# A change to a kernel

A Trainium2 kernel in raw Bass. Each change is traced through the code before it is run; then its result is given, and at the end why.

## The inputs

From the reference program:

~~~python
kernel_name = 'mk_adaln_d1_jaxref_r2_58bae6'
_drawn_inputs = setup_inputs
def setup_inputs(seed: int=0):
    np.random.seed(seed)
    _w = jnp.asarray
    def _L0_attn_setup():
        import jax, jax.numpy as jnp
        import numpy as np
        B, T, D, H = (4, 512, 512, 16)
        key = jax.random.key(seed)
        ks = jax.random.split(key, 7)
        x = jax.random.normal(ks[0], (B, T, D), dtype=jnp.float32)
        scale = 0.02
        Wq = jax.random.normal(ks[1], (D, D), dtype=jnp.float32) * scale
        Wk = jax.random.normal(ks[2], (D, D), dtype=jnp.float32) * scale
        Wv = jax.random.normal(ks[3], (D, D), dtype=jnp.float32) * scale
        bq = jax.random.normal(ks[4], (D,), dtype=jnp.float32) * scale
        bk = jax.random.normal(ks[5], (D,), dtype=jnp.float32) * scale
        bv = jax.random.normal(ks[6], (D,), dtype=jnp.float32) * scale
        temperature = jnp.ones((H, 1, 1), dtype=jnp.float32)
        return {'x': x, 'Wq': Wq, 'bq': bq, 'Wk': Wk, 'bk': bk, 'Wv': Wv, 'bv': bv, 'temperature': temperature}
    _L0_attn_in = _L0_attn_setup()
    def _L0_ffn_setup():
        import jax, jax.numpy as jnp
        import numpy as np
        CAPACITY_FACTOR = 0.5
        key = jax.random.key(seed)
        ks = jax.random.split(key, 5)
        B, S, D, F = (4, 2048, 512, 2048)
        scale_in = 1.0 / np.sqrt(D)
        scale_ff = 1.0 / np.sqrt(F)
        return {'hidden_states': jax.random.normal(ks[0], (B, S, D), dtype=jnp.float32), 'w_router': jax.random.normal(ks[1], (D,), dtype=jnp.float32) * scale_in, 'W1': jax.random.normal(ks[2], (D, F), dtype=jnp.float32) * scale_in, 'b1': jnp.zeros((F,), dtype=jnp.float32), 'W2': jax.random.normal(ks[3], (F, D), dtype=jnp.float32) * scale_ff, 'b2': jnp.zeros((D,), dtype=jnp.float32)}
    _L0_ffn_in = _L0_ffn_setup()
    _L0_c = _w((lambda *s: np.random.randn(*s).astype(np.float32) * 0.05)(8, 512))
    _L0_wmod = _w((lambda *s: np.random.randn(*s).astype(np.float32) * 0.05)(512, 6 * 512) * 512 ** (-0.5))
    _d = {'L0_attn_x': _L0_attn_in['x'], 'L0_attn_Wq': _L0_attn_in['Wq'], 'L0_attn_bq': _L0_attn_in['bq'], 'L0_attn_Wk': _L0_attn_in['Wk'], 'L0_attn_bk': _L0_attn_in['bk'], 'L0_attn_Wv': _L0_attn_in['Wv'], 'L0_attn_bv': _L0_attn_in['bv'], 'L0_attn_temperature': _L0_attn_in['temperature'], 'L0_ffn_w_router': _L0_ffn_in['w_router'], 'L0_ffn_W1': _L0_ffn_in['W1'], 'L0_ffn_b1': _L0_ffn_in['b1'], 'L0_ffn_W2': _L0_ffn_in['W2'], 'L0_ffn_b2': _L0_ffn_in['b2'], 'L0_c': _L0_c, 'L0_wmod': _L0_wmod}
    _x0 = _d['L0_attn_x']
    _d['L0_attn_x'] = jax.random.normal(jax.random.fold_in(jax.random.key(seed), 1), (8, 1024, 512), dtype=_x0.dtype)
    del _x0
    return _d
def setup_inputs(seed=0):
    import zlib
    import numpy as np
    out = dict(_drawn_inputs(seed))
    spreads = {'L0_attn_temperature': (1.0, 0.6), 'L0_ffn_b1': (0.0, 0.8), 'L0_ffn_b2': (0.0, 0.711)}
    factors = {'L0_attn_Wq': 6.634,
     'L0_attn_bq': 8.0,
     'L0_attn_Wk': 7.442,
     'L0_attn_bk': 8.0,
     'L0_attn_Wv': 7.631,
     'L0_attn_bv': 8.0}
    for name, (base, spread) in spreads.items():
        noise = np.random.default_rng([zlib.crc32(name.encode()), seed]).standard_normal(out[name].shape)
        drawn = base * np.exp(spread * noise) if base else spread * noise
        out[name] = jnp.asarray(drawn.astype(out[name].dtype))
    for name, factor in factors.items():
        out[name] = (out[name] * factor).astype(out[name].dtype)
    return out
~~~

## The kernel

This version passes the check below. Parts that the changes do not touch are left out, as marked.

~~~python
from contextlib import ExitStack
import concourse.bass as bass
from concourse import mybir
P = 128
B, T, D = 8, 1024, 512
H = 16
DH = D // H
F = 2048
KEEP = T // 2
CC = D // P
FC = F // P
HG = P // DH
TG = HG * DH * 2
SUBS = 2
PAIRS = SUBS * (T // P)
GB = T // TG
NG = B * GB
NQ = T // P
WS = 64.0
# ... lines 20 to 24 left out
TB = T // P
KT = KEEP // P
# ... lines 27 to 30 left out
F16 = mybir.dt.float16
# ... lines 32 to 34 left out
class Ranks:
    def __init__(self, nc, ctx):
        def sb(name, shape, dt=F32):
            return ctx.enter_context(nc.sbuf_tensor(name, shape, dt))
        def sem(name):
            return ctx.enter_context(nc.semaphore(name))
# ... lines 41 to 50 left out
        self.before = sb("before", [P, TB])
# ... lines 52 to 61 left out
        self.s_slot = sem("s_slot")
# ... lines 63 to 82 left out
def find_slots(nc, dve, r, tokens_b, count):
# ... lines 84 to 88 left out
    nc.vector.tensor_scalar(r.drop[:], r.rank[:], float(KEEP), BIG, ALU.is_ge, ALU.mult).then_inc(r.s_rank, 1)
    dve.wait_ge(r.s_rank, count(RANK_STEPS, 3))
    nc.vector.tensor_copy(r.tok8[:], tokens_b)
    nc.vector.scalar_tensor_tensor(out=r.slot[:], in0=r.rank[:], scalar=r.first[:, 0:1], in1=r.drop[:],
                                   op0=ALU.add, op1=ALU.add).then_inc(r.s_slot, 1)
    nc.vector.tensor_scalar(r.first[:], r.first[:], float(KEEP), None, ALU.add).then_inc(r.s_rank, 1)
    dve.wait_ge(r.s_rank, count(RANK_STEPS, 4))
def store_kept(nc, r, sel_rows, tiles):
    for t in tiles:
        nc.gpsimd.indirect_dma_start(sel_rows, bass.IndirectOffsetOnAxis(r.slot[:, t:t + 1], 0), r.tok8[:, t, :], None,
                                     bounds_check=B * KEEP - 1, oob_is_err=False).then_inc(r.s_sel, 16)
def block_phases(nc, x, w_qkv, b_qkv, temperature, w_router, w_ffn, c, w_mod, out, h_rows, mod_rows, first_rows, sel_rows, score_rows, r):
# ... lines 101 to 109 left out
    with ExitStack() as ctx:
        def sb(name, shape, dt):
            return ctx.enter_context(nc.sbuf_tensor(name, shape, dt))
        def pb(name, shape):
            return ctx.enter_context(nc.psum_tensor(name, shape, F32))
        def sem(name):
            return ctx.enter_context(nc.semaphore(name))
# ... lines 117 to 131 left out
        rows = sb("rows", [P, 4, D], F32)
# ... lines 133 to 146 left out
        stacks = [room2[:, 0:S_LEN].rearrange("p (k h n) -> p k h n", k=2, h=HG), sb("stacks1", [P, 2, HG, 2 * D], F16)]
        qT = [sb(f"qT{i}", [P, CC, 2 * P], F32) for i in range(2)]
        qn = sb("qn", [P, 2, 2, 2, DH], F32)
        probs = sb("probs", [P, PROBS, T], F32)
# ... lines 151 to 157 stand in the diff
        nmean2 = sb("nmean2", [P, SUBS], F32)
        rstd2 = sb("rstd2", [P, SUBS], F32)
        hbuf = sb("hbuf", [P, 2, SUBS, D], F32)
        base = sb("base", [P, 2, SUBS, D], F32)
        dot_out = sb("dot_out", [P, 2, D], BF16)
        c_sb = x2[0][0:B, 0]
# ... lines 164 to 167 left out
        mod_b = base[:, 0, 0]
        sign, size = hbuf[0:2 * DH, 0, 0], hbuf[0:2 * DH, 0, 1]
# ... lines 170 to 172 left out
        w1_16 = room1[:].rearrange("p (z c n) -> p z c n", z=2, c=CC)
        w2_16 = room2[:].rearrange("p (z f n) -> p z f n", z=2, f=FC)
        stage = room3
        b1_col = sb("b1_col", [P, FC], F32)
        warm2 = sb("warm2", [P, 1], F32)
        kept = sb("kept", [P, 2, KT, 2], F32)
        kept_i = sb("kept_i", [P, 2, KT], I32)
        f_lo0 = sb("f_lo0", [P, CC, KEEP], F16)
        mod_x = f_lo0[:].rearrange("p c n -> p (c n)").bitcast(F32).rearrange("p (j n) -> p j n", j=2)
        f_hi0 = qT[0][:].rearrange("p c n -> p (c n)").bitcast(F16).rearrange("p (c n) -> p c n", c=CC)
# ... lines 183 to 185 left out
        hs = [k_bias[:], late[:, 2 * CC * KEEP:].bitcast(F32).rearrange("p (k n) -> p k n", k=KT)]
        spare = probs[:].rearrange("p u (i n) -> p (u i) n", n=D)
        bs = [spare[:, KT * i:KT * (i + 1), :] for i in range(2)]
        g32 = spare[:, 8:10, :]
        g16 = spare[:, 10:13, :].bitcast(F16).rearrange("p i (a n) -> p i a n", a=2)
# ... lines 191 to 198 stand in the diff
        s_stage = [sem(f"s_stage{i}") for i in range(8)]
        s_b = sem("s_b")
# ... lines 201 to 206 stand in the diff
        s_ids = sem("s_ids")
        s_gh = [sem(f"s_gh{i}") for i in range(2)]
        s_gbs = [sem(f"s_gbs{i}") for i in range(2)]
# ... lines 210 to 235 left out
        s_wb = [sem(f"s_wb{i}") for i in range(CC)]
        s_x = [sem(f"s_x{i}") for i in range(4)]
        s_ga = sem("s_ga")
# ... lines 239 to 241 left out
        s_st = [sem(f"s_st{i}") for i in range(2)]
# ... lines 243 to 291 left out
        acc_free = sem("acc_free")
# ... lines 293 to 300 left out
        post_done = sem("post_done")
        block = ctx.enter_context(nc.Block())
        wa_stage = stacks[1][:].rearrange("p k h n -> p (k h n)").bitcast(F32).rearrange("p (c n) -> p c n", c=CC)
        wb_stage = [probs[:, 2 * cc:2 * cc + 2, :].rearrange("p a n -> p (a n)") for cc in range(CC)]
# ... lines 305 to 344 left out
        def _(sp):
            for i in range(2):
                sp.sem_inc(s_st[i], 16)
# ... lines 348 to 355 left out
            for cc in range(CC):
                sp.dma_start(wa_stage[:, cc], w_mod[cc * P:(cc + 1) * P, 0:2 * D]).then_inc(s_wa[cc], 16)
            stage_w(0, Wk)
            sp.dma_start(bk_stage, bk.partition_broadcast(P)).then_inc(s_bk, 16)
            sp.dma_start(temp_all[:], temperature.rearrange("h a b -> (h a b)").partition_broadcast(P)).then_inc(s_bk, 16)
# ... lines 361 to 363 left out
            sp.dma_start(v_bias[:], bv.partition_broadcast(P)).then_inc(s_in, 16)
# ... lines 365 to 370 left out
            sp.dma_start(router_row[:], w_router.partition_broadcast(P)).then_inc(s_rt, 16)
            def load_first_rows(b):
                for j in range(2):
                    sp.dma_start(mod_x[:, j, :], first_rows[b, j].partition_broadcast(P)).then_inc(s_mx, 16)
# ... lines 375 to 392 left out
            def store_rows(n, par):
                for h2 in range(2):
                    for t in range(2):
                        at = DH * (2 * t + h2)
                        sp.dma_start(h_g[n, h2, t], hbuf[at:at + DH, par]).then_inc(s_st[par], 16)
                        sp.dma_start(out_g[n, h2, t], base[at:at + DH, par]).then_inc(s_st[par], 16)
# ... lines 399 to 405 left out
            def store_modulation():
                sp.wait_ge(s_modv, 1)
                for i, (_, row) in enumerate(LATE_MODS):
                    sp.dma_start(mod_rows[:, row], mod_b[DH * i:DH * i + B]).then_inc(s_modst, 16)
                with nc.allow_non_contiguous_dma(reason="2048 biases, once"):
                    sp.dma_start(b1_col[:], b1.rearrange("(f p) -> p f", p=P)).then_inc(s_b, 16)
                sp.wait_ge(s_modst, 4 * 16)
            def number(e):
                return e if isinstance(e, int) else sp.snap(e)
            def store_scores(k):
                with nc.allow_non_contiguous_dma(reason="4 byte scores, a few thousand in all"):
                    sp.dma_start(score_rows[k].rearrange("(t p) -> p t", p=P), scores[:, bass.ds(k * TB + AHEAD, TB)]).then_inc(s_sc, 16)
            def load_scores(bat):
                sp.dma_start(r.srow[:], score_rows[bat].partition_broadcast(P)).then_inc(r.s_srow, 16)
            def load_kept(n):
                with nc.allow_non_contiguous_dma(reason="number and weight of 512 tokens"):
                    sp.wait_ge(r.s_sel, 16 * TB * (n + 1))
                    sp.dma_start(kept[:, n % 2], sel_b[n]).then_inc(s_kept[n % 2], 16)
            def load_weights(j):
# ... lines 425 to 427 left out
                else:
                    src = W2[k * 4 * P:(k + 1) * 4 * P, :].rearrange("(k p) n -> p k n", p=P)
# ... lines 430 to 445 stand in the diff
                    if last and g == GB - 2:
                        sp.wait_ge(s_ht, NG)
                        load_weights(0)
                    if last and g == GB - 1:
                        sp.wait_ge(r.s_slot, 1)
# ... lines 451 to 455 left out
                        sp.wait_ge(s_xm, 2 * (b * GB + g + 1))
                        load_first_rows(b + 1)
# ... lines 458 to 463 stand in the diff
                    else:
                        replicate((g + 1) % 2, 0, b * GB * 4 + 4 * (g + 1) + 2)
# ... lines 466 to 468 left out
                    if not (last and g == GB - 1):
                        sp.wait_ge(post_done, b * GB + g + 1)
                        store_rows(before[g], (g + 1) % 2)
                    if g == 0:
                        for j in range(1, 4):
                            sp.dma_start(rows[:, j, :], mod_rows[b, j].partition_broadcast(P)).then_inc(s_rows, 16)
# ... lines 475 to 481 left out
            sp.dma_start(b2_row, b2.partition_broadcast(P)).then_inc(s_b, 16)
            sp.dma_start(gb_row[:, 0], mod_rows[0, 3].partition_broadcast(P)).then_inc(s_gb[0], 16)
            for j in range(4, 7):
                load_weights(j)
            def transpose_rows(n):
                sp.wait_ge(rows_hi_done, n - 1)
                sp.wait_ge(ff1_pe, nth(n - 1, FC, 0))
                for a, half in enumerate((rows_hi, rows_lo)):
                    if a == 1:
# ... lines 491 to 502 stand in the diff
                    store_scores(B - 1)
                    sp.wait_ge(s_sc, 16 * (B + 1))
# ... lines 505 to 508 left out
                if n + 1 < B:
                    if n >= 1:
                        sp.wait_ge(s_gbb2, n)
                    sp.dma_start(gb_row[:, (n + 1) % 2], mod_rows[n + 1, 3].partition_broadcast(P)).then_inc(s_gb[(n + 1) % 2], 16)
                if n >= 1 and n + 1 < B:
                    transpose_rows(n + 1)
            for i in range(2):
                sp.wait_ge(s_st[i], 128 * (NG // 2 + i) + 16)
                sp.wait_ge(s_out[i], 16 * KT * B // 2)
# ... lines 518 to 520 left out
        def _(pe):
# ... lines 522 to 581 left out
            def late_modulation(cc):
                pe.wait_ge(s_wb[cc], 16)
# ... lines 584 to 600 left out
            pe.wait_ge(acc_free, 1)
# ... lines 602 to 613 left out
            def transpose_kept(n, cc, dst):
                if cc == 0:
                    pe.wait_ge(s_gh[n % 2], 16 * KT * (n // 2 + 1))
# ... lines 617 to 619 left out
            def body(b, last):
                for g in range(GB):
# ... lines 622 to 624 left out
                    end = last and g == GB - 1
# ... lines 626 to 681 left out
            def ff1(n, f):
# ... lines 683 to 686 left out
                if n == 0 and f % 4 == 0:
                    pe.wait_ge(w_lo, 2 * (f // 4) + 1)
                terms = [(cc, a, z) for cc in range(CC) for z, a in ((0, 0), (0, 1), (1, 0))]
                for t, (cc, a, z) in enumerate(terms):
                    if f == 0 and t % 3 == 0 and n < FIRST_BY_DMA:
                        pe.wait_ge(ft_lo, nth(n, CC, cc + 1))
                    if f == 0 and t == 0 and n >= FIRST_BY_DMA:
                        pe.wait_ge(s_ft, 16 * 2 * KT * (n - 1))
# ... lines 695 to 697 left out
            def ff2_of(n, f, kts=range(KT)):
                if n == 0 and f % 4 == 0:
                    pe.wait_ge(w_lo, 2 * (f // 4) + 2)
                pe.wait_ge(g_split, nth(n, FC, f + 1))
                for kt in kts:
                    if n and f == 0:
                        pe.wait_ge(acc_out, nth(n - 1, KT, kt + 1))
# ... lines 705 to 709 left out
            for n in ORDER:
                for f in range(FC):
# ... lines 712 to 717 left out
                    if n == 0 and 0 <= cc < CC:
                        if cc == 1:
                            pe.wait_ge(acc_free, 2 * NG + 1)
# ... lines 721 to 727 left out
        def _(act):
# ... lines 729 to 735 left out
            def evac_kv(g, kk, count, free, src=pj[:]):
# ... lines 737 to 739 left out
                nc.scalar.activation(kv32[kk % 2][:], src, ACT.Identity,
                                     scale=tempw_col[:, g:g + 1] if kk < 2 else 1.0 / WS).then_inc(kv_evac, 1)
# ... lines 742 to 750 left out
            def evac_q(par, s, count, src=pj[:]):
                act.wait_ge(q_pe, count)
                for ci in range(2):
                    cc = 2 * s + ci
                    a = nc.scalar.activation(qT[par][:, cc, :], src[:, ci * 2 * P:(ci + 1) * 2 * P], ACT.Identity,
                                             bias=bq_col[:, cc:cc + 1], scale=1.0 / WS)
# ... lines 757 to 769 left out
                part = slice(DH * hq, DH * (hq + 1))
                a = nc.scalar.activation(temp_col[part], temp_all[part].rearrange("p (g q) -> p q g", q=HG)[:, hq], ACT.Identity)
# ... lines 772 to 779 stand in the diff
            for kk in range(2, 4):
                act.wait_ge(kv_evac, kk + 1)
                act.wait_ge(v_hi, kk - 1)
                nc.scalar.activation(v16[:, 0, (kk - 2) * D:(kk - 1) * D], first32[kk - 1], ACT.Identity).then_inc(v_hi, 1)
# ... lines 784 to 789 stand in the diff
            act.wait_ge(s_ht, 1)
            evac_t(sc[:, 2, :], 2).then_inc(t_evac, 1)
            nc.scalar.activation(warm[:], warm[:], ACT.Identity).then_inc(slot_free, SLOTS - 1)
            def high_part(j):
                k = j // 2
                act.wait_ge(s_stage[j], 16)
                if j % 2 == 0:
                    dst = w1_16[:, 0, :, k * D:(k + 1) * D]
                else:
                    dst = w2_16[:, 0, 4 * k:4 * (k + 1), :]
                nc.scalar.activation(dst, stage[:, j % 2], ACT.Identity, scale=WS).then_inc(w_hi, 1)
# ... lines 801 to 803 left out
            def body(b, last):
                for g in range(GB):
                    n4 = b * (GB * 4) + 4 * (g + 1)
                    n2 = b * (GB * 2) + 2 * (g + 1)
                    end = last and g == GB - 1
                    for p in range(PAIRS):
# ... lines 810 to 814 left out
                        if p < 12 and p % 3 == 2 and not end:
                            evac_kv((g + 1) % GB, p // 3, n4 + p // 3 + 1, n4 + p // 3 - 1)
                        if (p == 13 or p == 15) and not end:
                            evac_q((g + 1) % 2, (p - 13) // 2, n2 + (p - 13) // 2 + 1)
                        if last and g == 1 and p == 2:
                            act.wait_ge(s_dot, 2 * (NG - 3) + 1)
                            nc.scalar.activation(r.e_neg[:, 0:LAST * TB], scores[:, AHEAD:AHEAD + LAST * TB], ACT.Exp, scale=-1.0).then_inc(s_exps, 1)
                        if end and p == 3:
# ... lines 823 to 826 left out
                        if end and p == 11:
                            high_part(1)
                        if end and p - 1 in KEPT_AT:
# ... lines 830 to 836 left out
            nc.scalar.activation(warm2[:], warm2[:], ACT.Gelu_apprx_tanh)
            act.wait_ge(s_b, 16)
# ... lines 839 to 845 stand in the diff
            HIGH_AT = {2: 3, 4: 4, 6: 5, 7: 6, 9: 7}
            for n in ORDER:
                for f in range(FC):
# ... lines 849 to 852 left out
                    nc.scalar.activation(g32[:, f % 2, :], ff[f % 2], ACT.Gelu_apprx_tanh, bias=b1_col[:, f:f + 1],
                                         scale=1.0 / WS).then_inc(gelu_done, 1)
                    if n == 0 and f in HIGH_AT:
                        high_part(HIGH_AT[f])
                    if n == 0 and f == 14:
                        act.wait_ge(s_dot, 2 * NG + 3)
                        nc.scalar.activation(r.e_neg[:, LAST * TB:], scores[:, AHEAD + LAST * TB:], ACT.Exp, scale=-1.0).then_inc(s_exps, 1)
# ... lines 860 to 865 left out
        def _(dve):
# ... lines 867 to 878 left out
            nc.vector.memset(acc[:], 0.0).then_inc(acc_free, 1)
# ... lines 880 to 884 left out
            nc.vector.tensor_tensor(cT[:, :, 0:B], pj[:, 0:CC * B].rearrange("p (c b) -> p c b", c=CC), c_exp[:], ALU.mult).then_inc(s_ctc, 1)
            def wait_alone(s, count):
                dve.wait_ge(s, count)
                dve.sem_inc(s_idle, 1)
# ... lines 889 to 906 left out
            def split_w(k, w16):
                dve.wait_ge(s_w[k], 16)
                nc.vector.tensor_scalar(w16[:, 0], w_stage[k], WS, None, ALU.mult).then_inc(s_wsplit, 1)
                dve.wait_ge(s_wsplit, 2 * k + 1)
                nc.vector.scalar_tensor_tensor(out=w16[:, 1], in0=w_stage[k], scalar=WS, in1=w16[:, 0],
                                               op0=ALU.mult, op1=ALU.subtract).then_inc(s_wsplit, 1)
            split_w(0, wk16)
            dve.wait_ge(s_temp, 1)
            nc.vector.tensor_scalar(tempw_col[:], temp_col[:], 1.0 / WS, None, ALU.mult).then_inc(s_bias, 1)
# ... lines 916 to 924 left out
            def first_piece(kk):
# ... lines 926 to 930 left out
                nc.vector.scalar_tensor_tensor(out=raw, in0=kv_first[kk], scalar=scale, in1=row,
                                               op0=ALU.mult, op1=ALU.add).then_inc(kv_evac, 1)
# ... lines 933 to 935 left out
            def first_low(kk):
                dst = (k16, v16)[kk // 2][:, :, (kk % 2) * D:(kk % 2 + 1) * D]
                dve.wait_ge(v_hi, kk)
                nc.vector.tensor_tensor(dst[:, 1], first32[kk - 1], dst[:, 0], ALU.subtract).then_inc(first_split, 1)
# ... lines 940 to 943 left out
            nc.vector.scalar_tensor_tensor(out=wq16[:, 1], in0=w_stage[2], scalar=WS, in1=wq16[:, 0],
                                           op0=ALU.mult, op1=ALU.subtract).then_inc(s_wsplit, 1)
# ... lines 946 to 958 left out
            def clamp_gates(step):
                gates = mod_b[0:2 * DH]
                if step == 0:
                    dve.wait_ge(s_modc, 1)
                    nc.vector.tensor_scalar(sign, gates, 0.0, 2.0, ALU.is_ge, ALU.mult).then_inc(s_v, 1)
                    nc.vector.scalar_tensor_tensor(out=size, in0=gates, scalar=-1.0, in1=gates, op0=ALU.mult, op1=ALU.max).then_inc(s_v, 1)
                else:
# ... lines 966 to 968 left out
                    nc.vector.scalar_tensor_tensor(out=gates, in0=size, scalar=GATE_MIN, in1=sign,
                                                   op0=ALU.max, op1=ALU.mult).then_inc(s_modv, 1)
# ... lines 971 to 974 left out
            def gated(b, g, s):
                dve.wait_ge(pv_done, pair_no(b, g, s * NQ + NQ - 1) + LAG)
                if g == 0 and s == 0:
                    dve.wait_ge(s_ga, b * 16 + 16)
                nc.vector.tensor_tensor(x2[g % 2][:, s, :], acc[:], rows[:, 0, :], ALU.mult).then_inc(acc_free, 1)
            def stats_of_x2(b, g, s):
                dve.wait_ge(x2_done, b * GB + g + 1)
                nc.vector.bn_stats(stats2[:, s, :], x2[(g + 1) % 2][:, s, :]).then_inc(s_bn2, 1)
# ... lines 983 to 987 left out
            def q_over_sums(b, g, quad):
# ... lines 989 to 996 left out
                nc.vector.tensor_tensor(
                    qn[:, par], qT[g % 2][:, i % CC:i % CC + 2, at:at + 2 * DH].rearrange("p c (h j) -> p c h j", j=DH),
                    rinv[:, par, :].rearrange("p (c h) -> p c h", c=2).unsqueeze(3).broadcast_to([P, 2, 2, DH]),
                    ALU.mult).then_inc(qn_done, 1)
# ... lines 1001 to 1007 left out
            def weights(part, count):
                dve.wait_ge(s_exps, count)
                nc.vector.tensor_scalar(r.e_neg[:, part], r.e_neg[:, part], 1.0, None, ALU.add).then_inc(s_tok, 1)
                dve.wait_ge(s_tok, 2 * count)
                nc.vector.reciprocal(r.tokens[:, part, 1], r.e_neg[:, part]).then_inc(s_tok, 1)
            def low_part(j):
                k = j // 2
                dve.wait_ge(w_hi, j + 1)
                if j % 2 == 0:
                    hi, lo = (w1_16[:, z, :, k * D:(k + 1) * D] for z in range(2))
                else:
                    hi, lo = (w2_16[:, z, 4 * k:4 * (k + 1), :] for z in range(2))
                nc.vector.scalar_tensor_tensor(out=lo, in0=stage[:, j % 2], scalar=WS, in1=hi, op0=ALU.mult,
                                               op1=ALU.subtract).then_inc(w_lo, 1)
# ... lines 1022 to 1024 left out
            def kept_low(n, cc, src):
                dve.wait_ge(ft_hi, nth(n, CC, cc + 1))
                nc.vector.tensor_tensor(fT16[n % 2][1][:, cc, :], src, fT16[n % 2][0][:, cc, :], ALU.subtract).then_inc(ft_lo, 1)
            def rows_low(n):
                dve.wait_ge(rows_hi_done, n - 1)
                if n > FIRST_BY_DMA:
                    dve.wait_ge(s_ft, 16 * 2 * KT * (n - 2))
                nc.vector.tensor_tensor(rows_lo, hs[n % 2], rows_hi, ALU.subtract).then_inc(rows_lo_done, 1)
            def rank_first(n):
                if n == 0:
                    nc.vector.tensor_copy(r.s8[:], scores[:, AHEAD:AHEAD + TB]).then_inc(s_s8, 1)
# ... lines 1036 to 1039 left out
            def body(b, last):
                for g in range(GB):
                    load = not (last and g >= GB - 3)
                    end = last and g == GB - 1
                    for p in range(PAIRS):
# ... lines 1045 to 1053 left out
                        if p == 11:
                            if end:
                                dve.wait_ge(post_done, NG - 1)
# ... lines 1057 to 1066 left out
                        if (p == 5 or p == 7) and not end:
                            stats_of_x2(b, g, (p - 5) // 2)
                        if p == 7 and not end:
                            aggregate2(b, g)
                        if (p == 9 or p == 13) and load:
                            if p == 9:
                                dve.wait_ge(s_xhat, b * GB + g + 3)
# ... lines 1074 to 1080 stand in the diff
                            rank_first(b * GB + g - RANK_FROM)
                        if last and g == 1 and p == 12:
                            weights(slice(0, LAST * TB), 1)
# ... lines 1084 to 1098 stand in the diff
                    return nth(n, per, off)
                if t == 0:
                    nc.vector.tensor_copy(r.s8[:], scores[:, n * TB + AHEAD:(n + 1) * TB + AHEAD]).then_inc(s_s8, 1)
# ... lines 1102 to 1105 left out
                count_ties(nc, dve, r, t, count)
                if t == TB - 1:
                    find_slots(nc, dve, r, r.tokens[:, n * TB:(n + 1) * TB, :], count)
# ... lines 1109 to 1117 stand in the diff
                    nc.vector.tensor_scalar(y[par][:, kt, :], gb_row[:, par], kept[:, par, kt, 1:2], None, ALU.mult).then_inc(y_gates, 1)
                dve.wait_ge(s_gbb2, n + 1)
                dve.wait_ge(s_gbs[par], 16 * KT * (n // 2 + 1))
                for kt in range(KT):
                    nc.vector.scalar_tensor_tensor(out=bs[par][:, kt, :], in0=gb_b2[:], scalar=kept[:, par, kt, 1:2],
                                                   in1=bs[par][:, kt, :], op0=ALU.mult, op1=ALU.add).then_inc(y_base, 1)
            def update_scaled(n, kt):
                par = n % 2
                dve.wait_ge(ff2_pe, nth(n, KT, kt + 1))
                dve.wait_ge(y_gates, nth(n, KT, kt + 1))
                nc.vector.scalar_tensor_tensor(out=y[par][:, kt, :], in0=ff2[kt], scalar=1.0 / WS, in1=y[par][:, kt, :],
                                               op0=ALU.mult, op1=ALU.mult).then_inc(acc_out, 1)
            def update_added(n, kt):
                par = n % 2
                dve.wait_ge(acc_out, nth(n, KT, kt + 1))
                dve.wait_ge(y_base, nth(n, KT, kt + 1))
# ... lines 1134 to 1136 left out
            for n in ORDER:
                for f in range(FC):
# ... lines 1139 to 1142 left out
                    nc.vector.tensor_tensor(g16[:, q % 3, 1, :], g32[:, f % 2, :], g16[:, q % 3, 0, :], ALU.subtract).then_inc(g_split, 1)
                    if n and f == 1:
                        for kt in range(KT):
                            update_scaled(n - 1, kt)
                        for kt in range(KT):
                            update_added(n - 1, kt)
# ... lines 1149 to 1159 stand in the diff
                            aggregate2(B, 0)
                        for t in TILES_AT.get(f, ()):
                            count_tile(1, t)
                        if f in LOW_AT and f > 2:
                            low_part(LOW_AT[f])
# ... lines 1165 to 1174 left out
                        if f == FC - 1:
                            weights(slice(LAST * TB, B * TB), 2)
# ... lines 1177 to 1193 left out
        def _(pool):
# ... lines 1195 to 1214 left out
            def wait_alone(s, count):
                pool.wait_ge(s, count)
                pool.sem_inc(s_idle, 1)
# ... lines 1218 to 1227 left out
            def split_hT(par, count, evacuated):
                wait_alone(*evacuated)
                nc.gpsimd.tensor_scalar(hT16[par][:, 0], hT32[:], 1.0, 1.0, ALU.mult, ALU.mult).then_inc(s_hi, 1)
                pool.wait_ge(s_hi, count)
                nc.gpsimd.tensor_tensor(hT16[par][:, 1], hT32[:], hT16[par][:, 0], ALU.subtract).then_inc(s_ht, 1)
            def split_kv(g, kk, count, own):
# ... lines 1234 to 1238 left out
                nc.gpsimd.tensor_scalar(dst[:, 0], kv32[kk % 2][:], 1.0, 1.0, ALU.mult, ALU.mult).then_inc(kv_hi, 1)
                pool.wait_ge(kv_hi, own)
                nc.gpsimd.tensor_tensor(dst[:, 1], kv32[kk % 2][:], dst[:, 0], ALU.subtract).then_inc(kv_split, 1)
# ... lines 1242 to 1244 left out
            for cc in range(CC):
                pool.wait_ge(t_part, cc + 1)
                nc.gpsimd.tensor_scalar(hT16[0][:, 0, cc], hT32[:, cc], 1.0, 1.0, ALU.mult, ALU.mult).then_inc(h_hi, 1)
                pool.wait_ge(h_hi, cc + 1)
                nc.gpsimd.tensor_tensor(hT16[0][:, 1, cc], hT32[:, cc], hT16[0][:, 0, cc], ALU.subtract).then_inc(h_part, 1)
# ... lines 1250 to 1257 left out
            def times_scale(n):
# ... lines 1259 to 1261 left out
                nc.gpsimd.tensor_tensor(xhat, xhat, mod_x[:, 1:2, :].broadcast_to([P, SUBS, D]), ALU.mult).then_inc(s_xm, 1)
# ... lines 1263 to 1266 left out
            def high_x(n):
                if n > 2:
                    pool.wait_ge(s_xt, prepared(n - 1))
                nc.gpsimd.tensor_scalar(x16[:, 0], xhat, 1.0, 1.0, ALU.mult, ALU.mult).then_inc(s_hi, 1)
            def low_x(n):
                pool.wait_ge(s_hi, n + 1)
                nc.gpsimd.tensor_tensor(x16[:, 1], xhat, x16[:, 0], ALU.subtract).then_inc(s_ht, 1)
            def begin_x(n):
                if n == 2:
                    pool.wait_ge(t_pe, 2)
                else:
                    pool.wait_ge(s_ht, n)
                normed_x(n % 4, n + 1)
                times_scale(n)
            def residual(b, g):
                x2_b = x2[(g + 1) % 2]
                pool.wait_ge(acc_free, b * (GB * SUBS) + g * SUBS + 2)
                nc.gpsimd.tensor_tensor(x2_b[:], x2_b[:], xt[(g + 3) % 4][:], ALU.add).then_inc(x2_done, 1)
            def normed_before(b, g):
                par = (g + 1) % 2
                pool.wait_ge(s_st[par], b * (128 * GB // 2) + 128 * (g // 2) + 16)
                normed(hbuf[:, par], x2[par], mv2, var2, nmean2, rstd2, s_agg2, s_var2, s_r2, s_xh2, b * GB + g + 1)
            def times_row(dst, a, row, op, done):
                nc.gpsimd.tensor_tensor(dst, a, rows[:, row:row + 1, :].broadcast_to([P, SUBS, D]), op).then_inc(s_hm, 1)
                pool.wait_ge(s_hm, done)
            def h_times(b, g):
                h = hbuf[:, (g + 1) % 2]
# ... lines 1294 to 1296 left out
                times_row(h, h, 1, ALU.mult, b * (3 * GB) + 3 * g + 1)
            def h_plus(b, g):
                h = hbuf[:, (g + 1) % 2]
                times_row(h, h, 2, ALU.add, b * (3 * GB) + 3 * g + 2)
            def base_times(b, g):
                par = (g + 1) % 2
                times_row(base[:, par], hbuf[:, par], 3, ALU.mult, b * (3 * GB) + 3 * g + 3)
            def base_plus(b, g):
                par = (g + 1) % 2
# ... lines 1306 to 1311 stand in the diff
                par = n % 2
                wait_alone(s_ids, n + 1)
                for kt in range(KT):
                    nc.gpsimd.indirect_dma_start(hs[par][:, kt, :], None, src,
                                                 bass.IndirectOffsetOnAxis(kept_i[:, par, kt:kt + 1], 0)).then_inc(s_gh[par], 16)
            def gather_base(par, src):
# ... lines 1318 to 1324 stand in the diff
                    n = b * GB + g + 2
                    nxt = (g + 1) % GB
                    prep = not (last and g >= GB - 2)
                    end = last and g == GB - 1
# ... lines 1329 to 1334 left out
                    if last and g == GB - 2:
                        store_kept(nc, r, sel_rows, range(2, 4))
                    if end:
                        gather_h(0, h_rows[0:T])
# ... lines 1339 to 1341 left out
                    if not end:
                        split_kv(nxt, 0, n4 + 1, n4 + 1 - 3)
                    if last and g == GB - 2:
                        store_kept(nc, r, sel_rows, range(4, 6))
                    behind_qn(b, g, 2)
                    residual(b, g)
                    if last and g == GB - 2:
                        store_kept(nc, r, sel_rows, range(6, TB))
                    if end:
# ... lines 1351 to 1364 left out
                    if n + 1 < NG:
                        begin_x(n + 1)
                    if last and g == GB - 3:
                        wait_alone(r.s_slot, 1)
                        store_kept(nc, r, sel_rows, range(0, 2))
# ... lines 1370 to 1389 stand in the diff
            def scatter(n):
                for kt in range(KT):
                    wait_alone(y_done, nth(n, KT, kt + 1))
                    nc.gpsimd.indirect_dma_start(out_rows, bass.IndirectOffsetOnAxis(kept_i[:, n % 2, kt:kt + 1], 0),
                                                 y[n % 2][:, kt, :], None).then_inc(s_out[n % 2], 16)
            for n in ORDER:
                if n:
                    scatter(n - 1)
                    wait_alone(s_out[(n - 1) % 2], 16 * KT * ((n - 1) // 2 + 1))
                if n and n + 1 < B:
                    wait_alone(r.s_slot, n + 2)
                    store_kept(nc, r, sel_rows, range(TB))
                    if n == B - 2:
                        for i in range(2):
                            pool.wait_ge(s_st[i], 128 * (NG // 2 + i) + 16)
                    gather_h(n + 1, h_rows[0:(n + 2) * T])
                    gather_base((n + 1) % 2, out_rows[0:(n + 2) * T])
            scatter(B - 1)
def bass_adaln_block(nc, x, Wq, bq, Wk, bk, Wv, bv, temperature, w_router, W1, b1, W2, b2, c, wmod, out):
    h_rows = nc.dram_tensor("h_rows", (B * T, D), F32, kind="Internal").ap()
    mod_rows = nc.dram_tensor("mod_rows", (B, 4, D), F32, kind="Internal").ap()
    first_rows = nc.dram_tensor("first_rows", (B, 2, D), F32, kind="Internal").ap()
    sel_rows = nc.dram_tensor("sel_rows", (B * KEEP, 2), F32, kind="Internal").ap()
    score_rows = nc.dram_tensor("score_rows", (B, T), F32, kind="Internal").ap()
# ... lines 1414 to 1434 left out
~~~

## The check

Each version is built for the chip and then run in the instruction-level simulator with its race detector on. The run must end, and the outputs must be finite and agree with the reference within bounds. A version can fail by a data race, a semaphore race, a deadlock, NaN or inf, wrong values, a read of memory that it has not written, or a refusal by the build. The simulator fills memory that was never written with NaN and refuses most reads of bytes that still belong to an earlier tile.

## Change 1, to the kernel above

~~~diff
--- before.py
+++ after.py
@@ -151,7 +151,8 @@
         nmax = sb("nmax", [P, PROBS], F32)
         rsum = sb("rsum", [P, 2, 4], F32)
         rinv = sb("rinv", [P, 2, 4], F32)
-        x2 = [sb(f"x2_{i}", [P, SUBS, D], F32) for i in range(2)]
+        x2_all = sb("x2", [P, 2, SUBS, D], F32)
+        x2 = [x2_all[:, i] for i in range(2)]
         stats2 = sb("stats2", [P, SUBS, 6], F32)
         mv2 = sb("mv2", [P, SUBS, 2], F32)
         var2 = sb("var2", [P, SUBS], F32)
@@ -191,8 +192,8 @@
         gb_row = spare[:, 13:15, :]
         b2_row = spare[:, 15, :]
         gb_b2 = sb("gb_b2", [P, D], F32)
-        rows_hi, rows_lo = (x2[i][:].rearrange("p s n -> p (s n)").bitcast(F16).rearrange("p (k n) -> p k n", k=KT) for i in range(2))
-        y = [hbuf[:].rearrange("p a b n -> p (a b) n"), base[:].rearrange("p a b n -> p (a b) n")]
+        rows_hi, rows_lo = (hbuf[:, i].rearrange("p s n -> p (s n)").bitcast(F16).rearrange("p (k n) -> p k n", k=KT) for i in range(2))
+        y = [x2_all[:].rearrange("p a b n -> p (a b) n"), base[:].rearrange("p a b n -> p (a b) n")]
         ff2 = [sc[:, 1 + k // 2, (k % 2) * D:(k % 2 + 1) * D] for k in range(KT)]
         ff = [sc[:, 0, k * D:(k + 1) * D] for k in range(2)]
         aux = [pj[:], acc[:]]
@@ -201,6 +202,7 @@
         s_gb = [sem(f"s_gb{i}") for i in range(2)]
         w_hi = sem("w_hi")
         w_lo = sem("w_lo")
+        s_wide = sem("s_wide")
         s_d = sem("s_d")
         s_s8 = sem("s_s8")
         s_kept = [sem(f"s_kept{i}") for i in range(2)]
@@ -430,16 +432,16 @@
                 if j >= 2:
                     sp.wait_ge(w_lo, j - 1)
                 sp.dma_start(stage[:, j % 2], src).then_inc(s_stage[j], 16)
+            def load_gates(b):
+                sp.wait_ge(acc_free, b * (GB * SUBS) + 2)
+                sp.dma_start(rows[:, 0, :], mod_rows[b, 0].partition_broadcast(P)).then_inc(s_ga, 16)
             def body(b, last):
                 ahead = [number(b * GB + g + 3 if g + 3 < GB else ((b + 1) % B) * GB + (g + 3) % GB) for g in range(GB)]
                 before = [number(b * GB + g - 1 if g >= 1 else ((b + B - 1) % B) * GB + GB - 1) for g in range(GB)]
                 batch_before = number((b + B - 1) % B)
                 for g in range(GB):
-                    if g == 0:
-                        if b == 0:
-                            store_modulation()
-                        sp.wait_ge(acc_free, b * (GB * SUBS) + 2)
-                        sp.dma_start(rows[:, 0, :], mod_rows[b, 0].partition_broadcast(P)).then_inc(s_ga, 16)
+                    if g == 0 and b:
+                        load_gates(b)
                     if b * GB + g == RANK_FROM:
                         sp.wait_ge(s_sc, 16 * 2)
                         load_scores(0)
@@ -458,6 +460,9 @@
                     sp.wait_ge(x2_done, b * GB + g + 1)
                     if not (last and g >= GB - 3):
                         load_x((g + 3) % 4, ahead[g])
+                    if g == 0 and b == 0:
+                        store_modulation()
+                        load_gates(b)
                     if last and g == GB - 1:
                         load_weights(1)
                         load_weights(2)
@@ -491,12 +496,12 @@
                         sp.wait_ge(rows_lo_done, n - 1)
                     for kt in range(KT):
                         sp.dma_start_transpose(fT16[n % 2][a][:, :, kt * P:(kt + 1) * P], half[:, kt, :]).then_inc(s_ft, 16)
-            sp.wait_ge(post_done, NG)
-            store_rows(NG - 2, (NG - 2) % 2)
             load_kept(1)
             load_weights(7)
             for n in ORDER:
                 if n == 0:
+                    sp.wait_ge(post_done, NG)
+                    store_rows(NG - 2, (NG - 2) % 2)
                     sp.wait_ge(post_done, NG + 1)
                     store_rows(NG - 1, (NG - 1) % 2)
                     sp.wait_ge(s_dot, 2 * NG + 3)
@@ -772,8 +777,6 @@
             a.then_inc(s_temp, 1)
             act.wait_ge(s_bias, 2)
             evac_kv(0, 0, 1, None, kv_first[0])
-            for cc in range(CC):
-                act.dma_start(wb_stage[cc], w_mod[cc * P:(cc + 1) * P, 2 * D:6 * D]).then_inc(s_wb[cc], 16)
             act.wait_ge(s_w[2], 16)
             act.wait_ge(s_wsplit, 4)
             nc.scalar.activation(wq16[:, 0], w_stage[2], ACT.Identity, scale=WS).then_inc(s_wsplit, 1)
@@ -784,6 +787,8 @@
             act.wait_ge(first_split, 3)
             for blk in range(P // DH):
                 act.dma_start(stacks[0][DH * blk:DH * (blk + 1), 1, 0, :], v16[0:DH, blk % 2, :]).then_inc(s_stk[1][0][0], 16)
+            for cc in range(CC):
+                act.dma_start(wb_stage[cc], w_mod[cc * P:(cc + 1) * P, 2 * D:6 * D]).then_inc(s_wb[cc], 16)
             act.wait_ge(s_in, 2 * 16)
             for i in range(2):
                 evac_q(0, i, i + 1, q_first[i])
@@ -839,7 +844,8 @@
             def rows_high(n):
                 act.wait_ge(s_gh[n % 2], 16 * KT * (n // 2 + 1))
                 if n == FIRST_BY_DMA:
-                    act.wait_ge(post_done, NG + 1)
+                    for i in range(2):
+                        act.wait_ge(s_st[i], 128 * (NG // 2 + i) + 16)
                 else:
                     act.wait_ge(s_ft, 16 * 2 * KT * (n - 2))
                 nc.scalar.activation(rows_hi, hs[n % 2], ACT.Identity).then_inc(rows_hi_done, 1)
@@ -1074,7 +1080,7 @@
                             stats_of_x((g + 3) % 4, (p - 9) // 4, b * 64 + 64 * ((g + 3) // 4 + 1))
                         if p == 14 and load:
                             aggregate(b * GB + g + 4)
-                        if p == 15 and not end:
+                        if p == 14 and not end:
                             dve.wait_ge(s_hm, b * (3 * GB) + 3 * g + 2)
                             dot_router(0, b, g)
                         if p == 12 and 0 <= b * GB + g - RANK_FROM < COUNTS:
@@ -1084,15 +1090,12 @@
                         if last and g == 1 and p == 14:
                             dve.wait_ge(s_tok, 3)
                             find_slots(nc, dve, r, r.tokens[:, 0:TB, :], only)
-                        if end and p == 7:
-                            low_part(0)
                         if end and p == PAIRS - 1:
                             kept_low(0, CC - 1, aux[0])
             for b in range(B - 1):
                 body(b, False)
             body(LAST, True)
             q_over_sums(B, -1, PAIRS // 2 - 1)
-            low_part(1)
             gated(B, -1, 1)
             def count_tile(n, t):
                 def count(per, off):
@@ -1109,9 +1112,11 @@
             def update_parts(n):
                 par = n % 2
                 if n == 0:
+                    dve.wait_ge(post_done, NG + 1)
+                    dve.wait_ge(s_b, 32)
+                if n == 1:
                     for i in range(2):
                         dve.wait_ge(s_st[i], 128 * (NG // 2 + i) + 16)
-                    dve.wait_ge(s_b, 32)
                 dve.wait_ge(s_gb[par], 16 * (n // 2 + 1))
                 nc.vector.tensor_tensor(gb_b2[:], gb_row[:, par], b2_row, ALU.mult).then_inc(s_gbb2, 1)
                 for kt in range(KT):
@@ -1149,11 +1154,11 @@
                     if n == 0:
                         if f in LOW_AT and f <= 2:
                             low_part(LOW_AT[f])
-                        if f == 0:
+                        if f == 5:
                             for s in range(SUBS):
                                 stats_of_x2(LAST, GB - 1, s)
                             aggregate2(LAST, GB - 1)
-                        if f == 5:
+                        if f == 9:
                             dve.wait_ge(s_xh2, NG)
                             for s in range(SUBS):
                                 stats_of_x2(B, 0, s)
@@ -1306,6 +1311,7 @@
                 nc.gpsimd.tensor_tensor(base[:, par], base[:, par], x2[par][:], ALU.add).then_inc(post_done, 1)
             def behind_qn(b, g, j):
                 wait_alone(qn_done, b * (GB * PAIRS // 2) + g * (PAIRS // 2) + j + 2)
+            begin_x(2)
             for k in range(2):
                 pool.wait_ge(s_stk[k][0][1], 128)
             def gather_h(n, src):
@@ -1318,7 +1324,14 @@
                 for kt in range(KT):
                     nc.gpsimd.indirect_dma_start(bs[par][:, kt, :], None, src,
                                                  bass.IndirectOffsetOnAxis(kept_i[:, par, kt:kt + 1], 0)).then_inc(s_gbs[par], 16)
-            begin_x(2)
+            def low_part(j):
+                wide = stage[:, j % 2]
+                lo = w1_16[:, 1, :, 0:D] if j == 0 else w2_16[:, 1, 0:4, :]
+                hi = w1_16[:, 0, :, 0:D] if j == 0 else w2_16[:, 0, 0:4, :]
+                pool.wait_ge(w_hi, j + 1)
+                nc.gpsimd.tensor_scalar(wide, wide, WS, None, ALU.mult).then_inc(s_wide, 1)
+                pool.wait_ge(s_wide, j + 1)
+                nc.gpsimd.tensor_tensor(lo, wide, hi, ALU.subtract).then_inc(w_lo, 1)
             def body(b, last):
                 for g in range(GB):
                     n4 = b * (GB * 4) + 4 * (g + 1)
@@ -1370,20 +1383,22 @@
             for b in range(B - 1):
                 body(b, False)
             body(LAST, True)
+            low_part(0)
+            low_part(1)
             wait_alone(pv_done, ALL_PAIRS)
             gather_base(0, out_rows[0:T])
             residual(B, 0)
+            wait_alone(r.s_slot, 2)
+            store_kept(nc, r, sel_rows, range(TB))
             normed_before(LAST, GB - 1)
             h_times(LAST, GB - 1)
             h_plus(LAST, GB - 1)
+            gather_h(1, h_rows[0:2 * T])
             base_times(LAST, GB - 1)
             base_plus(LAST, GB - 1)
-            wait_alone(r.s_slot, 2)
-            store_kept(nc, r, sel_rows, range(TB))
             normed_before(B, 0)
             h_times(B, 0)
             h_plus(B, 0)
-            gather_h(1, h_rows[0:2 * T])
             base_times(B, 0)
             base_plus(B, 0)
             gather_base(1, out_rows[0:2 * T])
~~~

### Trace

1. Hunks in order.
 - `x2` becomes two views of one buffer `x2_all`.
 - `rows_hi`/`rows_lo` move from `x2` to `hbuf`; `y[0]` moves from `hbuf` to `x2_all`.
 - A new semaphore `s_wide`.
 - SP: `load_gates` is factored out. For b=0, `store_modulation` and the gate load go behind `x2_done` and `load_x`.
 - SP: `store_rows(NG-2)` goes behind `load_kept(1)` and `load_weights(7)`.
 - ACT: the `wb_stage` loads go behind the `stacks[0]` DMAs.
 - ACT: `rows_high(2)` waits on `s_st` (taking FIRST_BY_DMA as 2).
 - DVE: `dot_router` moves from p=15 to p=14; `low_part(0)` and `low_part(1)` are removed; `update_parts` waits change; the late stats move from f=0,5 to f=5,9.
 - Pool: `begin_x(2)` is earlier; new `low_part(0)`, `low_part(1)`; the tail is reordered.

2. `x2_all` is [P,2,2,512] fp32, the same bytes as the two old tiles. `x2[i]` is [P,SUBS,D], so `x2[0][0:B, 0]` and `x2[g % 2][:, s, :]` keep their shapes. `y[0]` is [P,4,512] with KT=4. Half of `hbuf` holds 1024 fp32, or 2048 fp16, which is KT×D. Shapes close.

3. Does `update_parts(0)` write `x2_all` while it is still being read? GB=1024/256=4 and NG=32. `base_plus` is the last Pool reader, and post_done reaches 33 at `base_plus(B, 0)`. The new `dve.wait_ge(post_done, NG + 1)` waits for 33, and SP never stores `x2`. Closed. For n=1, `y[1]` is `base`, whose stores are counted by the `s_st` waits, now placed under `if n == 1`. Closed.

4. Does `rows_high(2)` overwrite `hbuf` during a store? One `store_rows` gives 8×16=128. Parity 0 ends at 128·16+16 and parity 1, with its extra first store, at 128·17+16. ACT waits for both values. `rows_low` follows through `rows_hi_done`. Closed.

5. Can the moved `store_modulation` clash with a writer of `mod_b` = `base[:, 0, 0]`? The first `base_times` on that half is g=1. It needs `residual(0,1)` with acc_free>=4, hence `gated(0,0,0)`, which waits for s_ga 16. `load_gates` follows `sp.wait_ge(s_modst, 4 * 16)`. Is there a cycle through x2_done>=1? `residual(0,0)` needs acc_free>=2, and the old SP code waited for that same value before loading the gates, so 2 is reached without s_ga. The place of `clamp_gates` among the DVE steps is left out; nothing printed makes a cycle.

6. ACT `wb_stage`: the loads write `probs` and are still issued before the ACT body. The new position follows `act.wait_ge(first_split, 3)`. Where PE calls `late_modulation` is left out, so nothing is concluded there.

7. Pool `begin_x(2)`: only the two `s_stk` waits stood between its old and new place, with no Pool output among them. An earlier signal cannot create a cycle. The storage of `xhat` is left out.

8. SP tail: does Pool need `store_rows(NG-2)` early? `normed_before(LAST,3)` waits for s_st[0] >= 7·256+128+16=1936, which is 15 stores. `normed_before(B,0)` waits for s_st[1] >= 2064, which is 16 stores. Both are issued inside the bodies. Closed.

9. Pool tail: `wait_alone(r.s_slot, 2)` now precedes `normed_before(LAST, 3)`, and DVE at f=9 waits `s_xh2, NG`. This closes only if the last `count_tile(1, 7)` comes before f=9. `TILES_AT` is left out. `gather_h(1)` before `normed_before(B,0)` likewise needs s_ids 2 before the last router product; that DVE line is left out. The p=14 `dot_router` depends on the hidden Pool place of `h_plus`. None of these is a finding.

10. Pool `low_part(0)`: it waits w_hi 1, so ACT has read `stage[:, 0]`. It scales `wide` in place, waits s_wide 1, then writes fp16 `lo` and increments w_lo. Operands are SBUF, which GpSimd may use. WS=64 is a power of two, so the value matches the old fused form. j=1 repeats this with w_hi 2 and s_wide 2.

11. Does SP block Pool? In the last group SP runs `load_weights(2)`, which waits w_lo>=1, now met only after Pool's body. The `store_rows(NG-2)` that followed has moved later, and step 8 shows Pool does not need it. The printed lines give no cycle.

12. Who increments w_lo now? Pool gives j=0,1; DVE still gives j=2..7 through `low_part(LOW_AT[f])`. Before, all eight came from DVE in program order, so w_lo=k meant that parts 0..k-1 were done. Is Pool's part 1 ordered before DVE's part 2?
 - DVE part 2 waits `w_hi, 3`, which is ACT `high_part(2)`, after `s_stage[2]`.
 - The SP load of stage 2 waits `w_lo, j - 1` = 1, met by Pool part 0 alone.
 - So Pool part 0 → load 2 → high 2 → DVE part 2 is a chain that leaves out Pool part 1. Pool still has two [P,2048] passes to do then.

13. Is there another edge? The old `low_part(1)` stood on DVE just before `gated(B, -1, 1)` and the f loop, and that edge is deleted. On `w_lo`, PE's `ff1(0,0)` waits only for 1, so gelu 0 and 1 can complete with part 1 unfinished. `ff2_of(0, 0)` waits w_lo>=2. It would order DVE's part 2 only if that part stands at an f whose `ff1` PE issues after `ff2_of(0,0)`. `LOW_AT` has an entry with f<=2, and the three slots of `g16` (`q % 3`) allow `ff2` to trail `ff1` by two. The exact PE loop and `LOW_AT` are left out.

14. Effect if no edge exists: w_lo=2 can be parts {0,1} or {0,2}. SP's `load_weights(3)` waits w_lo>=2, then overwrites `stage[:, 1]`, which Pool part 1 may still be scaling and reading. PE's `ff2_of(0,0)` at w_lo>=2 may read `w2_16[:, 1, 0:4]` before Pool writes it. The same wait can be met by different increments from two unordered engines. The race detector looks at order, not likely timing, so Pool's probable lead does not close this.

15. Weighing: the aliasing moves, store counts and gate load close on printed lines. The hidden positions in step 9 leave some deadlock risk. The fault the printed lines do support is w_lo, now raised by Pool and DVE with no printed edge from Pool's part 1 to DVE's part 2. The forecast is a semaphore race on w_lo, with moderate confidence, because PE's hidden issue order could still supply the missing edge.

Verdict before the run: it fails with a semaphore race (chance of passing: 42 in 100).

### Result

The version failed with a semaphore race.

~~~text
SemaphoreRace: DVE (I-22467) increments semaphore 118:w_lo from 2 to 3 and is not ordered after SP (I-2021)'s wait for it >= 2, which can be met by Pool (I-26474) (incremented it to 2) and also by this update: on hardware the wait may pass after either.
~~~

## Trying a fix

Step 12 found it: Pool's `low_part(1)` raises `w_lo` to 2, DVE's part 2 raises it to 3, unordered; SP's wait for 2 is in `load_weights(3)`. DVE must wait for Pool's second increment before part 2, which keeps both Pool parts.

~~~diff
--- before.py
+++ after.py
@@ -1019,4 +1019,6 @@
             def low_part(j):
                 k = j // 2
+                if j == 2:
+                    dve.wait_ge(w_lo, 2)
                 dve.wait_ge(w_hi, j + 1)
                 if j % 2 == 0:
~~~

The wait orders DVE's increments 3 to 8 after both Pool increments, so the waits of SP and PE for 1 or 2 have one possible source. Pool's two parts need only `w_hi` 1 and 2 and the end of its body, not DVE's part 2, so no printed cycle arises. The risk is a second fault: `update_parts(0)` no longer waits for `s_st`, so the first scatter may be unordered against the last output stores, and the positions in `TILES_AT` are left out. Chance of passing: 70 in 100.

The patched version passed the check.

The run confirms that `dve.wait_ge(w_lo, 2)` supplies the missing order; the patched version was not run on a chip. It cures the fault and keeps both Pool parts, giving up the overlap of DVE's part 2 with Pool's part 1. The forecast's "need only `w_hi` 1 and 2" omits `pool.wait_ge(s_wide, j + 1)`, met by Pool itself. Its claim about increments 3 to 8 takes part 2 as DVE's first part, which rests on the left-out `LOW_AT`. Its scatter doubt rested partly on left-out lines; no such race was reported.

## Why change 1 failed

A wait for a count is sound when every increment it did not count is ordered after the wait, or after the increments that it counted. The rule is settled from the tools' source. Before the change, DVE made all the increments in program order, so the order of the parts came for free. If DVE came first, SP could reload `stage[:, 1]` under Pool's part 1. A chip could be harmed too (not run), since its engines are ordered only by semaphores.

The trace in hindsight. The forecast was right. Steps 12 to 14 decided it and hold. The result settles the doubt in step 13: the left-out lines supplied no edge that orders DVE's increment. Steps 5, 6, 7, 9 and 13 rested partly on left-out lines. The patched version leaves the moves doubted in steps 5, 6, 7 and 9 in place, so those doubts cause no failure in the simulator there; that settles nothing about the chip. No second fault showed.

To carry over. When part of a sequence of increments moves to another engine, check for every wait on that semaphore that each increment it does not count is ordered after the wait, or after the increments that it counts; for a wait that counts two moved parts, a chain through only the first is not enough.
